# A change to a kernel

A Trainium2 kernel in Tile for eight cores. Each change is traced through the code before it is run; then its result is given, and at the end why.

## The inputs

From the reference program:

~~~python
kernel_name = 'mk_decoder_postln_d1_seqx_r8_d3d1ed'
~~~

The reference program's inputs, by name, type and shape, before any split over the cores:

~~~text
x: bfloat16 [64, 64, 256]
ctx_2048: bfloat16 [64, 64, 256]
L0_attn_qkv_w: bfloat16 [768, 256]
L0_attn_qkv_b: bfloat16 [768]
L0_attn_out_w: bfloat16 [256, 256]
L0_attn_out_b: bfloat16 [256]
L0_attn_alibi_slopes: bfloat16 [16]
L0_xattn_Wh: bfloat16 [2, 128, 128]
L0_xattn_wg_w: bfloat16 [256, 256]
L0_xattn_wo_w: bfloat16 [256, 256]
L0_xattn_gn_gamma: bfloat16 [256]
L0_xattn_gn_beta: bfloat16 [256]
L0_ffn_gate_w: bfloat16 [64, 256]
L0_ffn_experts_w1: bfloat16 [64, 176, 256]
L0_ffn_experts_w2: bfloat16 [64, 256, 176]
L0_ffn_shared_gate_up: bfloat16 [704, 256]
L0_ffn_shared_down: bfloat16 [256, 352]
~~~

## The kernel

This version passes the check below. Parts that the changes do not touch are left out, as marked.

~~~python
import contextlib
import functools
import math
import ml_dtypes
import numpy as np
import concourse.bass as bass
import concourse.tile as tile
from concourse import mybir
from concourse.libnrt import ArmIdentity, get_dma_mask_from_physical
AXES = ("core_a", "core_b", "hbm")
BF = mybir.dt.bfloat16
F32 = mybir.dt.float32
ALU = mybir.AluOpType
ACT = mybir.ActivationFunctionType
AX = mybir.AxisListType
NEG = -1.0e9
def input_shard_spec():
    return {
        "x": (AXES, None, None),
        "ctx_2048": (AXES, None, None),
        "L0_ffn_experts_w1": (AXES, None, None),
        "L0_ffn_experts_w2": (AXES, None, None),
    }
def _tables():
# ... lines 25 to 33 left out
    on = np.zeros((128, 2, 32))
# ... lines 35 to 45 left out
    t2["later"] = np.tile(np.where((p[:, None] >= 64) & (idx_[None, :] < p[:, None] - 64), 1.0, 0.0), (1, 2))
    t2["wq"] = np.where((p[:, None] - 32) // 8 == 0, 1.0, np.tile(-idx_[None, :], (128, 2)))
# ... lines 48 to 56 left out
    D = np.where(expo[None] <= 0, gam[:, None, None] ** expo[None], 0.0)
    D = D / np.sqrt(D.sum(-1))[:, None, :] / math.sqrt(128.0)
# ... lines 59 to 70 left out
def kernel(tc, ins, outs):
    nc = tc.nc
    out = outs[0]
    GROUPS = [list(range(8))]
    tabs = _tables()
    dram = [nc.inline_tensor(tb, name="tbl%d" % i) for i, (tb, _) in enumerate(tabs)]
    with contextlib.ExitStack() as outer:
        cp = outer.enter_context(tc.sbuf_pool(name="const", bufs=1))
        wp = outer.enter_context(tc.sbuf_pool(name="work", bufs=2))
        early = contextlib.ExitStack()
        ep = early.enter_context(tc.sbuf_pool(name="early", bufs=1))
        early_ps = contextlib.ExitStack()
        pp = early_ps.enter_context(tc.psum_pool(name="ps", bufs=1))
        taken = iter([7, 6, 0, 1, 2, 3, 0, 1, 4, 5, 6, 7,
                      0, 1, 2, 3, 4, 5, 6, 7, 0, 1, 4, 5, 2, 3, 2, 4, 5, 6, 7, 3,
                      2, 3, 0, 1, 6, 4, 5, 2, 3, 2, 6, 7, 0, 1, 2, 3,
                      4, 5, 0, 1, 2, 3, 0, 6, 7, 1, 2, 4, 5])
        def ps(dt=F32):
            return pp.tile([128, 512 if dt == F32 else 1024], dt, name="ps", tag="b%d" % next(taken))
        def pw(dt=F32):
            return [ps(dt), ps(dt)]
        nc.scalar.preload_act_table_set("natural_log_exp_and_others")
        wall = cp.tile([128, 8, 5888], BF, name="wall")
        sall = cp.tile([128, 8, 64], F32, name="sall")
        x_sb = ep.tile([128, 4, 256], BF, name="x_sb", tag="g7")
        nc.sync.dma_start(out=x_sb[:], in_=ins["x"][:, :, :].rearrange("b (s t) d -> (b s) t d", t=4))
        Ts = [(cp if i in (0, 2, 3) else ep).tile([128, tb.shape[1]], BF if i < 3 else F32, name="T%d" % i) for i, (tb, _) in enumerate(tabs)]
        TO = {n: (i, a, b) for i, (_, o) in enumerate(tabs) for n, (a, b) in o.items()}
        def tb_(n):
            i, a, b = TO[n]
            return Ts[i][:, a:b]
        nc.scalar.dma_start(out=Ts[0][:], in_=dram[0][:, :])
        wqkv = ep.tile([128, 6, 256], BF, name="wqkv", tag="g12")
        nc.sync.dma_start(out=wqkv[:], in_=ins["L0_attn_qkv_w"][:, :].rearrange("(c p) h -> p c h", p=128))
        slop = ep.tile([128, 16], BF, name="slop")
        nc.scalar.dma_start(out=slop[:], in_=ins["L0_attn_alibi_slopes"][:].rearrange("(o n) -> o n", o=1).broadcast_to([128, 16]))
        rows = ep.tile([6, 128], BF, name="rows")
        nc.scalar.dma_start(out=rows[:], in_=ins["L0_attn_qkv_b"][:].rearrange("(m p) -> m p", p=128))
        nc.sync.dma_start(out=Ts[3][:], in_=dram[3][:, :])
        sl24 = ep.tile([56, 2], BF, name="sl24")
        nc.scalar.dma_start(out=sl24[32:56, :], in_=ins["L0_attn_alibi_slopes"][:].rearrange("(g n r) -> g n r", g=1, r=2).broadcast_to([3, 8, 2]))
        nc.sync.dma_start(out=Ts[1][:], in_=dram[1][:, :])
        RmX = ep.tile([128, 2, 128], BF, name="RmX")
        i1, a1, b1 = TO["later"]
        for hf in range(2):
            nc.sync.dma_start(out=RmX[:, hf, :], in_=dram[1][:, a1:b1])
        orow = ep.tile([1, 256], BF, name="orow")
        nc.sync.dma_start(out=orow[:], in_=ins["L0_attn_out_b"][:].rearrange("(o n) -> o n", o=1))
        outw = ep.tile([128, 2, 256], BF, name="outw")
        nc.sync.dma_start(out=outw[:], in_=ins["L0_attn_out_w"][:, :].rearrange("(c p) h -> p c h", p=128))
        gate = ep.tile([64, 256], BF, name="gate")
        nc.sync.dma_start(out=gate[:], in_=ins["L0_ffn_gate_w"][:, :])
        ctx_sb = ep.tile([128, 4, 256], BF, name="ctx_sb")
        nc.sync.dma_start(out=ctx_sb[:], in_=ins["ctx_2048"][:, :, :].rearrange("(t b) s d -> (b s) t d", b=2))
        wh = ep.tile([128, 2, 128], BF, name="wh")
        nc.sync.dma_start(out=wh[:], in_=ins["L0_xattn_Wh"][:, :, :].rearrange("h d e -> d h e"))
        w1a = ep.tile([128, 8, 256], BF, name="w1a", tag="g4")
        w1b = ep.tile([96, 4, 256], BF, name="w1b")
        w1d = ins["L0_ffn_experts_w1"]
        nc.sync.dma_start(out=w1a[:], in_=w1d[:, 0:128, :].rearrange("a i h -> i a h"))
        for e2 in range(2):
            nc.scalar.dma_start(out=w1b[48 * e2:48 * e2 + 48], in_=w1d[e2::2, 128:176, :].rearrange("a i h -> i a h"))
        w2n = cp.tile([128, 2, 8, 176], BF, name="w2n", tag="g6")
        for c in range(2):
            nc.sync.dma_start(out=w2n[:, c, :, :], in_=ins["L0_ffn_experts_w2"][:, c * 128:(c + 1) * 128, :].rearrange("a p i -> p a i"))
        wg = ep.tile([128, 2, 256], BF, name="wg")
        nc.sync.dma_start(out=wg[:], in_=ins["L0_xattn_wg_w"][:, :].rearrange("(c p) h -> p c h", p=128))
        wo = ep.tile([128, 2, 256], BF, name="wo")
        nc.sync.dma_start(out=wo[:], in_=ins["L0_xattn_wo_w"][:, :].rearrange("(c p) h -> p c h", p=128))
        gnb = ep.tile([128, 2, 256], BF, name="gnb")
        nc.sync.dma_start(out=gnb[:, 0, :], in_=ins["L0_xattn_gn_gamma"][:].rearrange("(o n) -> o n", o=1).broadcast_to([128, 256]))
        nc.sync.dma_start(out=gnb[:, 1, :], in_=ins["L0_xattn_gn_beta"][:].rearrange("(o n) -> o n", o=1).broadcast_to([128, 256]))
        sgu = cp.tile([128, 2, 3, 256], BF, name="sgu")
# ... lines 144 to 147 left out
        sdn = cp.tile([128, 2, 352], BF, name="sdn")
# ... lines 149 to 151 left out
        ones = cp.tile([1, 128], BF, name="ones")
        nc.vector.memset(ones[:], 1.0)
        onec = cp.tile([128, 1], BF, name="onec")
        nc.vector.memset(onec[:], 1.0)
        vP = ep.tile([128, 4, 8, 64], BF, name="vP", tag="g5")
        nc.gpsimd.memset(vP[:], 0.0)
        eps = cp.tile([128, 2], F32, name="eps")
        nc.gpsimd.memset(eps[:, 0:1], 1e-5)
        nc.gpsimd.memset(eps[:, 1:2], 1e-3)
        mhalf = cp.tile([128, 1], F32, name="mhalf")
        nc.gpsimd.memset(mhalf[:], -0.5)
        ev = [0]
        latest = {}
        def evac(out_ap, in_ap, eng=None):
            ev[0] += 1
            e = eng or ("v" if ev[0] % 2 else "s")
            latest[e] = nc.vector.tensor_copy(out_ap, in_ap) if e == "v" else nc.scalar.copy(out_ap, in_ap)
        def trans(dst, s):
            np_ = s.shape[0]
            nc.tensor.transpose(dst, s, ident[0:np_, 0:np_])
        order = contextlib.ExitStack()
        order.enter_context(tc.manual_schedule(engines={mybir.EngineType.PE}))
        warm = ep.tile([128, 512], BF, name="warm", tag="g2")
# ... lines 175 to 178 left out
        def keep_clock(dst, n, src):
            for _ in range(n):
                nc.tensor.matmul(dst, lhsT=ident, rhs=src, start=True, stop=True, skip_group_check=True)
        xT = ep.tile([128, 2, 512], BF, name="xT", tag="g8")
# ... lines 183 to 187 left out
        wqT = ep.tile([128, 2, 6, 128], BF, name="wqT", tag="g14")
# ... lines 189 to 199 left out
        bcol = ep.tile([128, 6], F32, name="bcol")
        nc.vector.tensor_copy(bcol[:], t[:, 0:6])
        bvc = ep.tile([128, 2], BF, name="bvc")
        nc.vector.tensor_copy(bvc[:], t[:, 4:6])
        qbs = ep.tile([128, 2, 2], F32, name="qbs")
        nc.vector.tensor_tensor(qbs[:], bcol[:, 0:2].unsqueeze(2).to_broadcast([128, 2, 2]),
                                tb_("par").unsqueeze(1).to_broadcast([128, 2, 2]), ALU.mult)
        qE = ep.tile([128, 2, 8, 2, 64], BF, name="qE", tag="g3")
        kT = ep.tile([128, 2, 512], BF, name="kT", tag="g11")
# ... lines 209 to 227 left out
        wmine = cp.tile([128, 5888], BF, name="wmine", tag="g0")
        wm1 = wmine[:, 0:2816].rearrange("p (m n) -> p m n", m=4)
        wm2 = wmine[:, 2816:5888].rearrange("p (m n) -> p m n", m=4)
        nc.gpsimd.memset(wm2[:, :, 512:768], 0.0)
        def weights1(g, e_, one):
            m2 = slice(2 * g, 2 * g + 2)
            for hc in range(2):
                t = one(BF)
                for a in range(4):
                    trans(t[:, a * 128:(a + 1) * 128], w1a[:, 4 * g + a, hc * 128:(hc + 1) * 128])
                for m in range(2):
                    trans(t[:, 512 + m * 96:608 + m * 96], w1b[:, 2 * g + m, hc * 128:(hc + 1) * 128])
                evac(wm1[:, m2, hc * 352:hc * 352 + 256], t[:, 0:512].rearrange("p (m n) -> p m n", m=2), e_[hc])
                evac(wm1[:, m2, hc * 352 + 256:hc * 352 + 352], t[:, 512:704].rearrange("p (m n) -> p m n", m=2), e_[hc])
                yield
        def send_w(sem, *cols, after=None):
            for lo, hi in cols:
                cc.remote_dma_broadcast_einops(wall[:, :, lo:hi], wmine[:, lo:hi], remote_sem=cc.sems[sem], repeat="R p f -> S p R f")
                if after is not None:
                    tc.add_manual_dep(cc.last_trigger.ins, after.ins.name, mybir.DependencyInfo(mybir.DependencyClass.Sync, mybir.DependencyReason.DATA), reason="rank loads first")
            cc.wait_inc(cc.sems[sem], 16 * len(cols), acquire=[wall[:, :, lo:hi] for lo, hi in cols])
        def weights2(g, e_, one):
            m2 = slice(2 * g, 2 * g + 2)
            t0, t1 = one(BF), one(BF)
            for a in range(4):
                for c in range(2):
                    trans(t0[:, (a * 2 + c) * 128:(a * 2 + c + 1) * 128], w2n[:, c, 4 * g + a, 0:128])
            for m in range(2):
                for c in range(2):
                    for e2 in range(2):
                        nc.tensor.transpose(t1[64 * e2:64 * e2 + 48, m * 256 + c * 128:m * 256 + (c + 1) * 128], w2n[:, c, 4 * g + 2 * m + e2, 128:176],
                                            ident, tile_position=(0, 64 * e2))
            yield
            for m in range(2):
                evac(wm2[:, 2 * g + m, 0:512], t0[:, m * 512:(m + 1) * 512], e_[0])
            for e2 in range(2):
                P = slice(64 * e2, 64 * e2 + 48)
                evac(wm2[P, m2, 512:768], t1[P, 0:512].rearrange("p (m n) -> p m n", m=2), e_[1])
            yield
        biasS = ep.tile([128, 4, 2, 64], BF, name="biasS")
        tmpS = ep.tile([128, 4, 2, 64], F32, name="tmpS", tag="g13")
        slv = slop[:].rearrange("p (c j r) -> p j c r", c=2, j=4)
        with tc.high_priority(), tc.issue_after(latest["wq"].ins):
            for pr, eng in ((0, nc.vector), (1, nc.gpsimd)):
                P = slice(64 * pr, 64 * pr + 64)
# ... lines 273 to 275 left out
        P = slice(32, 56)
        v32 = ep.tile([56, 2, 64], F32, name="v32")
        lo32 = ep.tile([56, 2, 64], F32, name="lo32")
        hi = ep.tile([56, 2, 64], BF, name="hi")
# ... lines 280 to 284 left out
        for hf in range(2):
            nc.gpsimd.tensor_tensor(RmX[P, hf, :].rearrange("p (r q) -> p r q", r=2), v32[P], lo32[P], ALU.add)
        mneg = ep.tile([128, 2, 4, 2, 4], BF, name="mneg")
        def scores(bh, jjs, banks_):
            tv = {jj: bk.rearrange("p (c b k) -> p c b k", c=2, b=4) for jj, bk in zip(jjs, banks_)}
            for jj in jjs:
                nc.tensor.matmul(tv[jj], lhsT=ident, rhs=biasS[:, jj, :, :].unsqueeze(2).to_broadcast([128, 2, 4, 64]), start=True, stop=False, skip_group_check=True)
            yield
            for c in range(2):
                for b4 in range(4):
                    b = bh * 4 + b4
                    for jj in jjs:
                        rp = slice(32 * jj, 32 * jj + 32)
                        nc.tensor.matmul(tv[jj][:, c, b4, :], lhsT=qE[rp, c, b].rearrange("p r q -> p (r q)"), rhs=kT[rp, c, b * 64:(b + 1) * 64],
                                         start=False, stop=True, skip_group_check=True, tile_position=(32 * jj, 0))
            for jj in jjs:
                nc.vector.tensor_reduce(mneg[:, bh, jj], tv[jj], axis=AX.X, op=ALU.max, negate=True)
            yield
        PT = ep.tile([128, 4, 2, 2, 2, 2, 64], BF, name="PT", tag="g2")
        selm = tb_("selm").rearrange("p (j c b n) -> p j c b n", j=4, c=2, b=2)
        def scores_t(hf):
            tt_ = [ps() for jj in range(4)]
            for c in range(2):
                for b2 in range(2):
                    for bp in range(2):
                        b = hf * 4 + b2 * 2 + bp
                        for jj in range(4):
                            rp = slice(32 * jj, 32 * jj + 32)
                            o = tt_[jj][64 * bp:64 * bp + 64, (c * 2 + b2) * 128:(c * 2 + b2 + 1) * 128]
                            nc.tensor.matmul(o, lhsT=kT[rp, c, b * 64:(b + 1) * 64], rhs=qE[rp, c, b].rearrange("p r q -> p (r q)"),
                                             start=c == 0 and b2 == 0, stop=False, skip_group_check=True, tile_position=(32 * jj, 64 * bp))
            return tt_
        def row_max(hf):
            mt = ps(BF)
            nc.tensor.transpose(mt[0:32, 0:128], mneg[:, hf].rearrange("p j c b -> p (j c b)"), ident)
            with tc.high_priority():
                evac(RmX[0:32, hf, :], mt[0:32, 0:128], "s")
        def soft(hf, tt_, jjs=range(4)):
            for jj in jjs:
                for c in range(2):
                    for b2 in range(2):
                        nc.tensor.matmul(tt_[jj][:, (c * 2 + b2) * 128:(c * 2 + b2 + 1) * 128], lhsT=selm[:, jj, c, b2, :], rhs=RmX[:, hf, :], start=False, stop=True, skip_group_check=True)
                nc.scalar.activation(PT[:, jj, hf].rearrange("p c b r q -> p (c b r q)"), tt_[jj][:], ACT.Exp)
        y = cp.tile([128, 4, 256], BF, name="y")
        cctx = tc.collective(replica_groups=GROUPS, shared_outs=[wall[:], sall[:]], sems=5)
        cc = cctx.__enter__()
        sc0 = scores(0, range(4), [ps()[:] for jj in range(4)])
        next(sc0)
        next(sc0)
        wqv = wqT[:].rearrange("p c m n -> p c (m n)")
        t = pw()
        for tt in range(4):
# ... lines 337 to 339 left out
        vv = vP[:].rearrange("p (a b) j (r e d) -> p a b j r e d", a=2, r=2, e=2)
# ... lines 341 to 344 left out
        oT = ep.tile([128, 2, 8, 64], BF, name="oT", tag="g10")
        onesP = tb_("onesP").rearrange("p (r n) -> p r n", r=2)
        def pv_half(hf, banks_):
            db = [bk[:, 0:256] for bk in banks_]
            ob = [bk[:, 256:512] for bk in banks_]
            for par_ in range(2):
                for jj in range(4):
                    for bp in range(2):
                        P = slice(64 * bp, 64 * bp + 64)
                        nc.tensor.matmul(db[bp][32 * jj:32 * jj + 32].rearrange("p (f q) -> p f q", f=4),
                                         lhsT=onesP[P, par_, :],
                                         rhs=PT[P, jj, hf, :, :, par_, :].rearrange("p c b q -> p (c b) q"),
                                         start=par_ == 0, stop=False, skip_group_check=True, tile_position=(64 * bp, 32 * jj))
            for c in range(2):
                for b2 in range(2):
                    for par_ in range(2):
                        for jj in range(4):
                            for bp in range(2):
                                P = slice(64 * bp, 64 * bp + 64)
                                nc.tensor.matmul(ob[bp][32 * jj:32 * jj + 32, (c * 2 + b2) * 64:(c * 2 + b2 + 1) * 64],
                                                 lhsT=vP[P, hf * 2 + b2, c * 4 + jj, par_ * 32:par_ * 32 + 32],
                                                 rhs=PT[P, jj, hf, c, b2, par_, :],
                                                 start=c == 0 and b2 == 0 and par_ == 0, stop=False, skip_group_check=True, tile_position=(64 * bp, 32 * jj))
            for bp in range(2):
                rc = wp.tile([128, 256], F32, name="rc")
                nc.scalar.activation(rc[:], db[bp], ACT.Ln)
                nc.scalar.activation(rc[:], rc[:], ACT.Exp, scale=-1.0)
                nc.vector.tensor_tensor(oT[:, :, bass.ds(hf * 4 + bp, 2, 2), :], ob[bp].rearrange("p (c b q) -> p c b q", c=2, b=2),
                                        rc[:].rearrange("p (c b q) -> p c b q", c=2, b=2), ALU.mult)
        st0 = scores_t(0)
        sc1 = scores(1, [0, 1], [w[:] for w in pw()])
        next(sc1)
        next(sc1)
        row_max(0)
        sc2 = scores(1, [2, 3], [w[:] for w in pw()])
        next(sc2)
        next(sc2)
        soft(0, st0)
        st1 = scores_t(1)
        row_max(1)
        soft(1, st1)
        cT = ep.tile([128, 2, 512], BF, name="cT", tag="g12")
        whT = ep.tile([128, 2, 128], BF, name="whT")
        for c in range(2):
            t = ps(BF)
            for tt in range(4):
                trans(t[:, tt * 128:(tt + 1) * 128], ctx_sb[:, tt, c * 128:(c + 1) * 128])
            trans(t[:, 512:640], wh[:, c, :])
            evac(cT[:, c], t[:, 0:512], "v")
            evac(whT[:, c], t[:, 512:640], "v")
        pv_half(0, pw())
        w1 = weights1(0, "vv", ps)
        next(w1)
        pv_half(1, pw())
        owT = ep.tile([128, 2, 256], BF, name="owT")
        gT = cp.tile([128, 2, 64], BF, name="gT")
        t = ps(BF)
        for c in range(2):
            for m in range(2):
                trans(t[:, (c * 2 + m) * 128:(c * 2 + m + 1) * 128], outw[:, m, c * 128:(c + 1) * 128])
        for hc in range(2):
            trans(t[:, 512 + hc * 64:576 + hc * 64], gate[:, hc * 128:(hc + 1) * 128])
        nc.vector.tensor_copy(owT[:].rearrange("p c n -> p (c n)"), t[:, 0:512])
        nc.vector.tensor_copy(gT[:].rearrange("p c (m r e) -> p c m r e", m=4, r=8), t[:, 512:640].rearrange("p (c r m e) -> p c m r e", c=2, r=8, m=4))
        next(w1)
        send_w(0, (0, 1408))
        t = ps()
        for c in range(2):
            nc.tensor.matmul(t[0:1, 0:256], lhsT=bvc[:, c:c + 1], rhs=owT[:, c, :], start=c == 0, stop=False, skip_group_check=True)
        nc.tensor.matmul(t[0:1, 0:256], lhsT=ones[:, 0:1], rhs=orow[:], start=False, stop=True, skip_group_check=True)
        brow = ep.tile([1, 256], BF, name="brow")
        nc.vector.tensor_copy(brow[:], t[0:1, 0:256])
        zb = [ps(), ps()]
# ... lines 418 to 421 left out
        K1 = ep.tile([128, 2, 512], BF, name="K1", tag="g14")
        for h in range(2):
            t = ps()
            nc.tensor.matmul(t[:], lhsT=wh[:, h, :], rhs=cT[:, h], start=True, stop=True)
            evac(K1[:, h], t[:], "s")
        oTf = oT[:].rearrange("p c b q -> p c (b q)")
        def half_stats(pieces, e, nm):
            n = len(pieces)
            mv = wp.tile([128, n, 2], F32, name="mv" + nm)
            for i in range(n):
                st = wp.tile([128, 6], F32, name="st")
                nc.vector.bn_stats(st[:], pieces[i])
                nc.vector.bn_aggr(mv[:, i, :], st[:])
            r = wp.tile([128, n], F32, name="rstd" + nm)
            nc.scalar.activation(r[:], mv[:, :, 1], ACT.Ln, bias=eps[:, e:e + 1])
            nc.scalar.activation(r[:], r[:], ACT.Exp, scale=-0.5)
            return mv, r
        def normalize(dst, srcs, mv, r, engs, nm):
            if "s" in engs:
                m = wp.tile([128, 2], F32, name="nmr" + nm)
                nc.vector.scalar_tensor_tensor(m[:], mv[:, :, 0], -1.0, r[:], ALU.mult, ALU.mult)
            for i in range(2):
                if engs[i] == "v":
                    nc.vector.tensor_scalar(dst[i], srcs[i], mv[:, i, 0:1], r[:, i:i + 1], ALU.subtract, ALU.mult)
                else:
                    latest["n"] = nc.scalar.activation(dst[i], srcs[i], ACT.Identity, bias=m[:, i:i + 1], scale=r[:, i:i + 1])
# ... lines 448 to 450 left out
        K2 = ep.tile([128, 2, 512], BF, name="K2", tag="g3")
        t_k2 = pw()
        for h in range(2):
            nc.tensor.matmul(t_k2[h][:], lhsT=whT[:, h, :], rhs=K1[:, h], start=True, stop=True)
        for h in range(2):
            evac(K2[:, h], t_k2[h][:], "s")
        w2 = weights2(0, "ss", ps)
        next(w2)
        keep_clock(t_k2[0][:], 3, cT[:, 0])
        x1b = ep.tile([128, 4, 256], BF, name="x1b")
# ... lines 461 to 466 left out
        x1T = ep.tile([128, 2, 4, 2, 64], BF, name="x1T", tag="g9")
        tx = [ps(BF), ps(BF)]
        for tt in range(2):
# ... lines 470 to 478 left out
        smine = ep.tile([128, 64], F32, name="smine")
# ... lines 480 to 488 left out
        w_sent = cc.last_trigger.ins
        cc.wait_inc(cc.sems[4], 16, acquire=[sall[:]], block_collective=True)
        Wga = ep.tile([128, 4, 256], BF, name="Wga", tag="g5")
        Wgm = ep.tile([128, 4, 256], BF, name="Wgm", tag="g3")
        Wbt = ep.tile([128, 4, 256], BF, name="Wbt", tag="g14")
# ... lines 494 to 501 left out
        V = ep.tile([128, 2, 512], BF, name="V", tag="g13")
# ... lines 503 to 507 left out
        for bh in range(2):
            evac(V[:, bh], t[bh][:], "vs"[bh])
        with tc.issue_after(w_sent):
            nc.gpsimd.tensor_tensor(Wbt[:], Wga[:], gnb[:, 1, :].unsqueeze(1).to_broadcast([128, 4, 256]), ALU.mult)
        for _ in weights1(1, "ss", ps):
            pass
        send_w(2, (1408, 2816))
        w2 = weights2(1, "ss", ps)
        next(w2)
        next(w2)
        early_ps.close()
        pa = outer.enter_context(tc.psum_pool(name="pa", bufs=1, reuse_waits="tile"))
        pr = outer.enter_context(tc.psum_pool(name="pr", bufs=4, reuse_waits="tile"))
        mid = contextlib.ExitStack()
        pc = mid.enter_context(tc.psum_pool(name="pc", bufs=1, reuse_waits="tile"))
        banks, turn = [pr] * 4, [0]
        def rot(dt=F32):
            turn[0] += 1
            pool = banks[turn[0] % len(banks)]
            return pool.tile([128, 512 if dt == F32 else 1024], dt, name="rot", tag="rot")
        ssum = ep.tile([128, 64], F32, name="ssum")
# ... lines 529 to 531 left out
        AT = ep.tile([128, 64], BF, name="AT")
        sneg = ep.tile([128, 64], F32, name="sneg")
# ... lines 534 to 536 left out
        ob = pc.tile([128, 2, 2, 2, 128], F32, name="ob")
        for g in range(2):
            for bh in range(2):
                for h in range(2):
                    P = slice(64 * h, 64 * h + 64)
                    nc.tensor.matmul(ob[64 * bh:64 * bh + 64, h, g], lhsT=AT[P, :], rhs=V[P, bh, g * 256:(g + 1) * 256], start=g == 0, stop=True, skip_group_check=True, tile_position=(64 * h, 64 * bh))
        sguT = cp.tile([128, 2, 2, 352], BF, name="sguT")
        sdT = cp.tile([128, 3, 256], BF, name="sdT")
        tsg = []
        def shared_w1(*hcs):
            for hc in hcs:
                t = rot(BF)
                for g in range(2):
                    for k in range(3):
                        n = 128 if k < 2 else 96
                        trans(t[:, g * 352 + k * 128:g * 352 + k * 128 + n], sgu[0:n, g, k, hc * 128:(hc + 1) * 128])
                tsg.append(t)
        def shared_w2():
            t = rot(BF)
            tv = t[:, 0:768].rearrange("p (k h) -> p k h", k=3)
            for k in range(3):
                n = 128 if k < 2 else 96
                for c in range(2):
                    trans(tv[0:n, k, c * 128:(c + 1) * 128], sdn[:, c, k * 128:k * 128 + n])
            nc.scalar.copy(sdT[:, 0:2], tv[:, 0:2])
            nc.scalar.copy(sdT[0:96, 2], tv[0:96, 2])
        G = ep.tile([128, 4, 256], BF, name="G", tag="g11")
        dg = ep.tile([128, 4, 128], BF, name="dg", tag="Rm")
# ... lines 565 to 569 left out
        GT = ep.tile([128, 2, 2, 4, 64], BF, name="GT", tag="g8")
        GTf = GT[:].rearrange("p c h b s -> p c (h b s)")
        x2b = cp.tile([128, 4, 256], BF, name="x2b")
        x2T = cp.tile([128, 2, 2, 2, 128], BF, name="x2T")
        zt = [pa.tile([128, 256], F32, name="z", tag="acc%d" % i) for i in range(2)]
        zs = [z[:] for z in zt]
        keep_clock(zs[0], 5, cT[:, 0, 0:256])
        mid.close()
        pr2 = outer.enter_context(tc.psum_pool(name="pr2", bufs=2, reuse_waits="tile"))
        gts = []
        for c in range(2):
# ... lines 581 to 593 left out
        for i in range(2):
            zt.append(pr2.tile([128, 512], F32, name="rot", tag="rot"))
            zs.append(zt[-1][:, 0:256])
            nc.tensor.matmul(zs[2 + i], lhsT=ident, rhs=x1b[:, 2 + i, :], start=True, stop=False, skip_group_check=True)
        def z_out(t):
            for c in range(2):
                nc.tensor.matmul(zs[t], lhsT=GTf[:, c, t::4], rhs=wo[:, c, :], start=False, stop=c == 1, skip_group_check=True)
# ... lines 601 to 611 left out
        comb = cp.tile([128, 4, 64], BF, name="comb")
        mk = cp.tile([128, 4, 64], BF, name="mk")
        rk = cp.tile([128, 4, 64], BF, name="rk")
        cmax = cp.tile([1, 2, 32], F32, name="cmax")
        dp = outer.enter_context(tc.tile_pool(name="scratch", bufs=1, space=bass.MemoryType.DRAM))
        rts = [dp.tile([128, 2, 128], BF, name="rt%d" % g) for g in range(2)]
        lts, nms, m8s, ees, sms, rtb = {}, {}, {}, {}, {}, {}
        def x2_t(g):
            t = rot(BF)
            for c in range(2):
                for i in range(2):
                    trans(t[:, (c * 2 + i) * 128:(c * 2 + i + 1) * 128], x2b[:, 2 * g + i, c * 128:(c + 1) * 128])
            with tc.issue_after(latest["mk"].ins) if g else contextlib.nullcontext():
                evac(x2T[:, g].rearrange("p c i n -> p (c i n)"), t[:, 0:512], "v")
        def logits(g):
# ... lines 627 to 631 left out
            m8s[g] = m8 = wp.tile([128, 2, 8], F32, name="m8")
            for i in range(2):
                nc.vector.max(m8[:, i, :], lg[:, i])
            nm = wp.tile([128, 2], F32, name="nm8")
# ... lines 636 to 638 left out
        def exps(g):
            lg, m8, nm = lts[g], m8s[g], nms[g]
            ees[g] = ee = wp.tile([128, 2, 64], F32, name="ee")
            sms[g] = sm = wp.tile([128, 2], F32, name="sm")
            e6 = wp.tile([128, 6], F32, name="e6")
            for i in range(2):
                nc.scalar.activation(ee[:, i], lg[:, i], ACT.Exp, bias=nm[:, i:i + 1])
                latest["e"] = nc.scalar.activation(e6[:], m8[:, i, 0:6], ACT.Exp, bias=nm[:, i:i + 1], accum_out=sm[:, i:i + 1])
        def ranks(g):
            mkf = mk[:, 2 * g:2 * g + 2].rearrange("p i e -> p (i e)")
            rtb[g] = rt = rot()
            nc.tensor.matmul(rt[:, 0:128], lhsT=tb_("tri"), rhs=mkf, start=True, stop=True, skip_group_check=True)
            nc.tensor.matmul(rt[:, 128:256], lhsT=mkf, rhs=tb_("tri"), start=False, stop=True, skip_group_check=True)
            nc.tensor.matmul(rt[0:1, 256:384], lhsT=onec[:], rhs=mkf, start=False, stop=True, skip_group_check=True)
            nc.vector.tensor_copy(rk[:, 2 * g:2 * g + 2].rearrange("p i e -> p (i e)"), rt[:, 0:128])
        def weights(g):
            rc6 = wp.tile([128, 2], F32, name="rc6")
            nc.vector.reciprocal(rc6[:], sms[g][:])
            for i in range(2):
                nc.vector.scalar_tensor_tensor(comb[:, 2 * g + i], ees[g][:, i], rc6[:, i:i + 1], mk[:, 2 * g + i], ALU.mult, ALU.mult)
        def publish(g):
            RT = wp.tile([128, 2, 128], BF, name="RT")
            nc.scalar.copy(RT[:, 0, :], rtb[g][:, 128:256])
            ct = rot(BF)
            trans(ct[:, 0:128], comb[:, 2 * g:2 * g + 2].rearrange("p i e -> p (i e)"))
            nc.vector.tensor_copy(RT[:, 1, :], ct[:, 0:128])
            nc.sync.dma_start(out=rts[g][:], in_=RT[:])
            nc.vector.tensor_reduce(cmax[:, g, :], rtb[g][0:1, 256:384].rearrange("p (i s e) -> p s i e", i=2, e=2), axis=AX.XY, op=ALU.max)
# ... lines 667 to 669 left out
        w1v = wall[:, :, 0:2816].rearrange("p r (m n) -> p r m n", m=4)
        w2v = wall[:, :, 2816:5888].rearrange("p r (m n) -> p r m n", m=4)
        def build_sel(gr, rk_, x, sel=None, tiles=(0, 1)):
            g, q = gr
            if sel is None:
                sel = fp.tile([128, 2, 32, 16], BF, name="sel" + x, bufs=1 if x else 3)
            for i in tiles:
                nc.vector.tensor_tensor(sel[:, i], iota, rk_[:, 2 * g + i, 16 * q:16 * q + 16].unsqueeze(1).to_broadcast([128, 32, 16]), ALU.is_equal)
            return sel
        loads = []
        def load_ranks(gr, x):
            g, q = gr
            rb = fp.tile([128, 8, 2, 128], BF, name="rb" + x, bufs=1 if x else 3)
            src = rts[g][:].rearrange("(i q k j) w n -> q i k (j w n)", i=2, q=4, k=2)[q]
            for i in range(2):
                for k in range(2):
                    p = 64 * i + 32 * k
                    loads.append(nc.sync.dma_start(out=rb[p:p + 32].rearrange("p j w n -> p (j w n)"), in_=src[i, k].unsqueeze(0).to_broadcast([32, 2048])))
            return rb
        def sel_t(gr, rb, r, x):
            st = fp.tile([128, 8, 128], BF, name="selT" + x, bufs=1 if x else 2)
            nc.vector.scalar_tensor_tensor(st[:], rb[:, :, 0, :], slot[:, r:r + 1], rb[:, :, 1, :], ALU.is_equal, ALU.mult)
            return st
        def gather(gr, sel, x):
            g, q = gr
            xg = fp.tile([128, 2, 16, 2, 32], BF, name="xg" + x, bufs=1 if x else 2)
            for i in range(2):
                for hc in range(2):
                    t = rot()
                    nc.tensor.matmul(t[:], lhsT=x2b[:, 2 * g + i, hc * 128:(hc + 1) * 128], rhs=sel[:, i].rearrange("p s e -> p (s e)"), start=True, stop=True)
                    evac(xg[:, hc, :, i, :], t[:].rearrange("p (s e) -> p e s", s=32), "vs"[(hc + i) % 2])
            return xg
        def w_of(q, e):
            return w1v[:, e // 2, q, :]
        def w2_of(q, e):
            return w2v[:, e // 2, q, :]
        def up_main(gr, xg, x):
            q = gr[1]
            hA = fp.tile([128, 16, 64], BF, name="hA" + x, bufs=1 if x else 2)
            for half in range(2):
                t = rot()
                for k in range(8):
                    e = half * 8 + k
                    for hc in range(2):
                        o = hc * 352 + (e % 2) * 128
                        nc.tensor.matmul(t[:, k * 64:(k + 1) * 64], lhsT=w_of(q, e)[:, o:o + 128], rhs=xg[:, hc, e].rearrange("p i s -> p (i s)"),
                                         start=k == 0 and hc == 0, stop=hc == 1, skip_group_check=True)
                nc.scalar.activation(hA[:, half * 8:half * 8 + 8, :].rearrange("p e n -> p (e n)"), t[:], ACT.Silu)
            return hA
        def up_tail(gr, xg, x):
            q = gr[1]
            hB = fp.tile([128, 8, 64], BF, name="hB" + x, bufs=1 if x else 2)
            t = rot()
            for k in range(8):
                for hc in range(2):
                    for e2 in range(2):
                        o = hc * 352 + 256 + e2 * 48
                        n = min(64, 704 - o)
                        nc.tensor.matmul(t[64 * e2:64 * e2 + n, k * 64:(k + 1) * 64], lhsT=w_of(q, 2 * k)[:, o:o + n], rhs=xg[:, hc, 2 * k + e2].rearrange("p i s -> p (i s)"),
                                         start=k == 0 and hc == 0, stop=hc == 1, skip_group_check=True, tile_position=(0, 64 * e2))
            nc.scalar.activation(hB[:].rearrange("p e n -> p (e n)"), t[:], ACT.Silu)
            return hB
        def down(gr, hA, hB, x):
            q = gr[1]
            ys = fp.tile([128, 4, 2, 256], BF, name="ys" + x, bufs=1 if x else 2)
# ... lines 735 to 743 left out
            for kk in range(4):
                for kp in range(2):
                    for i in range(2):
                        for e2 in range(2):
                            k = kp * 4 + kk
                            p = 64 * i + 32 * kp
                            P = slice(64 * e2, 64 * e2 + 48)
# ... lines 751 to 756 left out
        def combine(gr, st, ys, last=False):
            g = gr[0]
            for j in range(8):
                for i in range(2):
                    P = slice(64 * i, 64 * i + 64)
                    nc.tensor.matmul(acc[i][:, g], lhsT=st[P, j, :], rhs=ys[P, j // 2, j % 2, :], start=False, stop=last and j == 7, skip_group_check=True, tile_position=(64 * i, 0))
        def routed(grs, rk_, r, x="", extra={}, after={}, late={}, last={}):
            sels, rbs = {}, {}
            def prep(n):
                if n < len(grs):
                    sels[n] = build_sel(grs[n], rk_, x)
            def prep2(n):
                if n < len(grs):
                    rbs[n] = load_ranks(grs[n], x)
# ... lines 771 to 799 left out
        hss = {}
        def shared_mm(g, k, p_):
            n = 128 if k < 2 else 96
            for gu in range(2):
                for hc in range(2):
                    nc.tensor.matmul(p_[0:n, gu * 256:(gu + 1) * 256], lhsT=sguT[:, hc, gu, k * 128:k * 128 + n], rhs=x2T[:, g, hc].rearrange("p i n -> p (i n)"),
                                     start=gu == 0 and hc == 0, stop=hc == 1, skip_group_check=True)
            return p_
        def shared_up(g, k, p_=None):
            n = 128 if k < 2 else 96
            p_ = p_ or shared_mm(g, k, rot())
            sg = fp.tile([128, 256], BF, name="sg")
            nc.scalar.activation(sg[0:n], p_[0:n, 0:256], ACT.Silu)
            hss[g, k] = hs_ = fp.tile([128, 256], BF, name="hs", bufs=3)
            nc.vector.tensor_tensor(hs_[0:n], sg[0:n], p_[0:n, 256:512], ALU.mult)
        def residual(g):
            for i in range(2):
                nc.tensor.matmul(acc[i][:, g], lhsT=ident, rhs=x2b[:, 2 * g + i, :], start=g == 0, stop=False, skip_group_check=True)
        def shared_down(g, k):
            n = 128 if k < 2 else 96
            for i in range(2):
                nc.tensor.matmul(acc[i][:, g], lhsT=hss[g, k][0:n, i * 128:(i + 1) * 128], rhs=sdT[0:n, k, :], start=False, stop=False, skip_group_check=True)
        early.close()
        fp = outer.enter_context(tc.sbuf_pool(name="ffn", bufs=2, reuse_waits="tile"))
        part = functools.partial
        def w_late():
            send_w(3, (4352, 5888), after=loads[-1])
        def up_down(ups, downs):
            for gk in downs:
                shared_down(*gk)
            for gk in ups:
                shared_up(*gk)
# ... lines 832 to 836 left out
        with tc.high_priority():
# ... lines 838 to 844 left out
            su = [shared_mm(0, 0, pa.tile([128, 512], F32, name="su", tag="acc0"))]
# ... lines 846 to 848 left out
            tl = wp.tile([128, 1], BF, name="tl")
            with tc.issue_after(latest["e"].ins):
                tli = nc.scalar.activation(tl[:], ees[1][:, 1, 0:1], ACT.Silu)
            su.append(shared_mm(0, 1, pa.tile([128, 512], F32, name="su", tag="acc1")))
            ranks(1)
        weights(0)
        def mid1():
            publish(0)
            weights(1)
        def mid2():
            with tc.issue_after(tli.ins):
                for k in range(2):
                    shared_up(0, k, su[k])
            acc.extend(pa.tile([128, 2, 256], F32, name="acc%d" % i, tag="acc%d" % i) for i in range(2))
        acc = []
        yall = cp.tile([128, 8, 1024], BF, name="yall", tag="g0")
# ... lines 865 to 869 left out
        over = cp.tile([1, 32], F32, name="over")
        nc.vector.tensor_tensor(over[:], cmax[:, 0], cmax[:, 1], ALU.max)
        c1 = cp.tile([1, 1], F32, name="c1")
        nc.vector.tensor_reduce(c1[:], over[:], axis=AX.X, op=ALU.max)
        ci = cp.tile([1, 2], mybir.dt.int32, name="ci")
        nc.vector.tensor_copy(ci[:, 0:1], c1[:])
        call = nc.values_load(ci[:, 0:1], min_val=0, max_val=128)
        with tc.If(call > 32, preferred_fallthrough_block=False):
            past = fp.tile([1, 32], F32, name="past", bufs=1)
# ... lines 879 to 883 left out
            with tc.For_i(0, turns) as _:
                t8 = fp.tile([1, 8], F32, name="t8", bufs=1)
                i8 = fp.tile([1, 8], mybir.dt.uint32, name="i8", bufs=1)
                nc.vector.max(t8[:], over[:])
                nc.vector.max_index(i8[:], t8[:], over[:])
                p_ = nc.values_load(i8[:, 0:1], min_val=0, max_val=31)
                base = (p_ % 8) * 5888
                o1 = nc.s_assert_within(base + (p_ // 8) * 704, 0, 7 * 5888 + 3 * 704)
                o2 = nc.s_assert_within(base + (p_ // 8) * 768 + 2816, 2816, 7 * 5888 + 3 * 768 + 2816)
                wx = fp.tile([128, 1472], BF, name="wx", bufs=1)
                nc.vector.tensor_copy(wx[:, 0:704], wf[:, bass.ds(o1, 704)])
                nc.vector.tensor_copy(wx[:, 704:1472], wf[:, bass.ds(o2, 768)])
                for e2 in range(2):
                    P = slice(64 * e2, 64 * e2 + 48)
                    xh = fp.tile([128, 2, 512], BF, name="xh", bufs=1)
# ... lines 899 to 905 left out
                    wv = fp.tile([128, 4, 1], F32, name="wv", bufs=1)
                    nc.vector.scalar_tensor_tensor(wv[:], rk[:, :, bass.ds(p_ * 2 + e2, 1)], -96.0, comb[:, :, bass.ds(p_ * 2 + e2, 1)], ALU.is_ge, ALU.mult)
                    yo = fp.tile([128, 4, 256], BF, name="yo", bufs=1)
# ... lines 909 to 916 left out
        def ln3(g, on_act):
            mv = wp.tile([128, 2, 2], F32, name="mv3")
            r = wp.tile([128, 2], F32, name="rstd3")
            for i in range(2):
                st = wp.tile([128, 6], F32, name="st3")
# ... lines 922 to 929 left out
            m = wp.tile([128, 1], F32, name="nmr3")
# ... lines 931 to 933 left out
        def send(g, go, wait):
            H = slice(512 * g, 512 * g + 512)
            for arm in tc.SwitchCoreId([mybir.EngineType.Pool], n=128):
# ... lines 937 to 939 left out
                for t in go:
                    T = slice(256 * t, 256 * t + 256)
                    cc.remote_dma(yall[:, rank, T], y[:, t, :], remote_sem=cc.sems[g], pid=dst.pnc, routing_id=dst.rid,
                                  dma_engine_mask=get_dma_mask_from_physical(arm.pa.phys, dst.phys))
                if rank == 0 and wait:
                    total = 2 * sum(bin(get_dma_mask_from_physical(c.pa.phys, dst.phys)).count("1") for c in chip)
                    cc.wait_inc(cc.sems[g], total, acquire=[yall[:, :, H]])
            if wait:
                nc.sync.dma_start(out=ov[:, :, 2 * g:2 * g + 2, :].rearrange("p r t d -> p r (t d)"), in_=yall[:, :, H])
        with tc.collective(replica_groups=GROUPS, shared_outs=[yall[:]], sems=2) as cc:
# ... lines 950 to 958 left out
~~~

## The check

Each version is built for the chip and then run in the instruction-level simulator with its race detector on. The run must end, and the outputs must be finite and agree with the reference within bounds. A version can fail by a data race, a semaphore race, a deadlock, NaN or inf, wrong values, a read of memory that it has not written, or a refusal by the build. The simulator fills memory that was never written with NaN and refuses most reads of bytes that still belong to an earlier tile. Tile gives a tile its slot at its first write; tiles of one tag take their slots in the order in which the code first writes them, while other ready work may be reordered; a deadlock over slots is found when the kernel is built.

## Change 1, to the kernel above

~~~diff
--- before.py
+++ after.py
@@ -81,10 +81,10 @@
         ep = early.enter_context(tc.sbuf_pool(name="early", bufs=1))
         early_ps = contextlib.ExitStack()
         pp = early_ps.enter_context(tc.psum_pool(name="ps", bufs=1))
-        taken = iter([7, 6, 0, 1, 2, 3, 0, 1, 4, 5, 6, 7,
-                      0, 1, 2, 3, 4, 5, 6, 7, 0, 1, 4, 5, 2, 3, 2, 4, 5, 6, 7, 3,
-                      2, 3, 0, 1, 6, 4, 5, 2, 3, 2, 6, 7, 0, 1, 2, 3,
-                      4, 5, 0, 1, 2, 3, 0, 6, 7, 1, 2, 4, 5])
+        taken = iter([0, 1, 2, 3, 4, 5, 2, 3, 6, 7, 1, 0,
+                      2, 3, 4, 5, 6, 7, 1, 0, 2, 3, 6, 7, 4, 5, 4, 5, 6, 7, 1, 0, 4,
+                      5, 2, 3, 4, 5, 6, 7, 1, 0, 4, 5, 2, 3, 6, 7,
+                      1, 0, 2, 3, 4, 5, 2, 6, 7, 1, 0, 3, 4])
         def ps(dt=F32):
             return pp.tile([128, 512 if dt == F32 else 1024], dt, name="ps", tag="b%d" % next(taken))
         def pw(dt=F32):
@@ -226,7 +226,7 @@
                 else:
                     nc.scalar.activation(kT[:, c, :], t[:], ACT.Identity, bias=bcol[:, 3:4])
         wmine = cp.tile([128, 5888], BF, name="wmine", tag="g0")
-        wm1 = wmine[:, 0:2816].rearrange("p (m n) -> p m n", m=4)
+        wm1 = wmine[:, 0:2816].rearrange("p (h m n) -> p h m n", h=2, m=4)
         wm2 = wmine[:, 2816:5888].rearrange("p (m n) -> p m n", m=4)
         nc.gpsimd.memset(wm2[:, :, 512:768], 0.0)
         def weights1(g, e_, one):
@@ -237,8 +237,8 @@
                     trans(t[:, a * 128:(a + 1) * 128], w1a[:, 4 * g + a, hc * 128:(hc + 1) * 128])
                 for m in range(2):
                     trans(t[:, 512 + m * 96:608 + m * 96], w1b[:, 2 * g + m, hc * 128:(hc + 1) * 128])
-                evac(wm1[:, m2, hc * 352:hc * 352 + 256], t[:, 0:512].rearrange("p (m n) -> p m n", m=2), e_[hc])
-                evac(wm1[:, m2, hc * 352 + 256:hc * 352 + 352], t[:, 512:704].rearrange("p (m n) -> p m n", m=2), e_[hc])
+                evac(wm1[:, hc, m2, 0:256], t[:, 0:512].rearrange("p (m n) -> p m n", m=2), e_[hc])
+                evac(wm1[:, hc, m2, 256:352], t[:, 512:704].rearrange("p (m n) -> p m n", m=2), e_[hc])
                 yield
         def send_w(sem, *cols, after=None):
             for lo, hi in cols:
@@ -318,7 +318,7 @@
             mt = ps(BF)
             nc.tensor.transpose(mt[0:32, 0:128], mneg[:, hf].rearrange("p j c b -> p (j c b)"), ident)
             with tc.high_priority():
-                evac(RmX[0:32, hf, :], mt[0:32, 0:128], "s")
+                evac(RmX[0:32, hf, :], mt[0:32, 0:128], "sv"[hf])
         def soft(hf, tt_, jjs=range(4)):
             for jj in jjs:
                 for c in range(2):
@@ -326,7 +326,7 @@
                         nc.tensor.matmul(tt_[jj][:, (c * 2 + b2) * 128:(c * 2 + b2 + 1) * 128], lhsT=selm[:, jj, c, b2, :], rhs=RmX[:, hf, :], start=False, stop=True, skip_group_check=True)
                 nc.scalar.activation(PT[:, jj, hf].rearrange("p c b r q -> p (c b r q)"), tt_[jj][:], ACT.Exp)
         y = cp.tile([128, 4, 256], BF, name="y")
-        cctx = tc.collective(replica_groups=GROUPS, shared_outs=[wall[:], sall[:]], sems=5)
+        cctx = tc.collective(replica_groups=GROUPS, shared_outs=[wall[:], sall[:]], sems=6)
         cc = cctx.__enter__()
         sc0 = scores(0, range(4), [ps()[:] for jj in range(4)])
         next(sc0)
@@ -366,7 +366,7 @@
                                                  rhs=PT[P, jj, hf, c, b2, par_, :],
                                                  start=c == 0 and b2 == 0 and par_ == 0, stop=False, skip_group_check=True, tile_position=(64 * bp, 32 * jj))
             for bp in range(2):
-                rc = wp.tile([128, 256], F32, name="rc")
+                rc = wp.tile([128, 256], F32, name="rc", bufs=4)
                 nc.scalar.activation(rc[:], db[bp], ACT.Ln)
                 nc.scalar.activation(rc[:], rc[:], ACT.Exp, scale=-1.0)
                 nc.vector.tensor_tensor(oT[:, :, bass.ds(hf * 4 + bp, 2, 2), :], ob[bp].rearrange("p (c b q) -> p c b q", c=2, b=2),
@@ -380,22 +380,12 @@
         next(sc2)
         next(sc2)
         soft(0, st0)
+        w1 = weights1(0, "vv", ps)
+        next(w1)
+        send_w(0, (0, 704))
         st1 = scores_t(1)
         row_max(1)
         soft(1, st1)
-        cT = ep.tile([128, 2, 512], BF, name="cT", tag="g12")
-        whT = ep.tile([128, 2, 128], BF, name="whT")
-        for c in range(2):
-            t = ps(BF)
-            for tt in range(4):
-                trans(t[:, tt * 128:(tt + 1) * 128], ctx_sb[:, tt, c * 128:(c + 1) * 128])
-            trans(t[:, 512:640], wh[:, c, :])
-            evac(cT[:, c], t[:, 0:512], "v")
-            evac(whT[:, c], t[:, 512:640], "v")
-        pv_half(0, pw())
-        w1 = weights1(0, "vv", ps)
-        next(w1)
-        pv_half(1, pw())
         owT = ep.tile([128, 2, 256], BF, name="owT")
         gT = cp.tile([128, 2, 64], BF, name="gT")
         t = ps(BF)
@@ -406,24 +396,32 @@
             trans(t[:, 512 + hc * 64:576 + hc * 64], gate[:, hc * 128:(hc + 1) * 128])
         nc.vector.tensor_copy(owT[:].rearrange("p c n -> p (c n)"), t[:, 0:512])
         nc.vector.tensor_copy(gT[:].rearrange("p c (m r e) -> p c m r e", m=4, r=8), t[:, 512:640].rearrange("p (c r m e) -> p c m r e", c=2, r=8, m=4))
-        next(w1)
-        send_w(0, (0, 1408))
+        pv_half(0, pw())
+        cT = ep.tile([128, 2, 512], BF, name="cT", tag="g12")
+        whT = ep.tile([128, 2, 128], BF, name="whT")
+        def ctx_t(c):
+            t = ps(BF)
+            for tt in range(4):
+                trans(t[:, tt * 128:(tt + 1) * 128], ctx_sb[:, tt, c * 128:(c + 1) * 128])
+            trans(t[:, 512:640], wh[:, c, :])
+            evac(cT[:, c], t[:, 0:512], "v")
+            evac(whT[:, c], t[:, 512:640], "v")
+        ctx_t(0)
         t = ps()
         for c in range(2):
             nc.tensor.matmul(t[0:1, 0:256], lhsT=bvc[:, c:c + 1], rhs=owT[:, c, :], start=c == 0, stop=False, skip_group_check=True)
         nc.tensor.matmul(t[0:1, 0:256], lhsT=ones[:, 0:1], rhs=orow[:], start=False, stop=True, skip_group_check=True)
         brow = ep.tile([1, 256], BF, name="brow")
         nc.vector.tensor_copy(brow[:], t[0:1, 0:256])
+        pv_half(1, pw())
+        ctx_t(1)
+        next(w1)
+        send_w(5, (1408, 2112))
         zb = [ps(), ps()]
         zs = [zb[t % 2][:, (t // 2) * 256:(t // 2 + 1) * 256] for t in range(4)]
         for g in range(2):
             nc.tensor.matmul(zb[g][:].rearrange("p (t d) -> p t d", t=2), lhsT=ident, rhs=x_sb[:, g::2, :], start=True, stop=False, skip_group_check=True)
             nc.tensor.matmul(zb[g][:], lhsT=ones[:], rhs=brow[:].unsqueeze(1).to_broadcast([1, 2, 256]), start=False, stop=False, skip_group_check=True)
-        K1 = ep.tile([128, 2, 512], BF, name="K1", tag="g14")
-        for h in range(2):
-            t = ps()
-            nc.tensor.matmul(t[:], lhsT=wh[:, h, :], rhs=cT[:, h], start=True, stop=True)
-            evac(K1[:, h], t[:], "s")
         oTf = oT[:].rearrange("p c b q -> p c (b q)")
         def half_stats(pieces, e, nm):
             n = len(pieces)
@@ -448,6 +446,11 @@
         for t in range(4):
             for c in range(2):
                 nc.tensor.matmul(zs[t], lhsT=oTf[:, c, t::4], rhs=owT[:, c], start=False, stop=c == 1, skip_group_check=True)
+        K1 = ep.tile([128, 2, 512], BF, name="K1", tag="g14")
+        for h in range(2):
+            t = ps()
+            nc.tensor.matmul(t[:], lhsT=wh[:, h, :], rhs=cT[:, h], start=True, stop=True)
+            evac(K1[:, h], t[:], "s")
         K2 = ep.tile([128, 2, 512], BF, name="K2", tag="g3")
         t_k2 = pw()
         for h in range(2):
@@ -667,7 +670,7 @@
         fp = None
         iota = tb_("iota").rearrange("p (s e) -> p s e", s=32)
         slot = tb_("slot")
-        w1v = wall[:, :, 0:2816].rearrange("p r (m n) -> p r m n", m=4)
+        w1v = wall[:, :, 0:2816].rearrange("p r (h m n) -> p r h m n", h=2, m=4)
         w2v = wall[:, :, 2816:5888].rearrange("p r (m n) -> p r m n", m=4)
         def build_sel(gr, rk_, x, sel=None, tiles=(0, 1)):
             g, q = gr
@@ -699,8 +702,8 @@
                     nc.tensor.matmul(t[:], lhsT=x2b[:, 2 * g + i, hc * 128:(hc + 1) * 128], rhs=sel[:, i].rearrange("p s e -> p (s e)"), start=True, stop=True)
                     evac(xg[:, hc, :, i, :], t[:].rearrange("p (s e) -> p e s", s=32), "vs"[(hc + i) % 2])
             return xg
-        def w_of(q, e):
-            return w1v[:, e // 2, q, :]
+        def w_of(q, e, hc):
+            return w1v[:, e // 2, hc, q, :]
         def w2_of(q, e):
             return w2v[:, e // 2, q, :]
         def up_main(gr, xg, x):
@@ -711,8 +714,8 @@
                 for k in range(8):
                     e = half * 8 + k
                     for hc in range(2):
-                        o = hc * 352 + (e % 2) * 128
-                        nc.tensor.matmul(t[:, k * 64:(k + 1) * 64], lhsT=w_of(q, e)[:, o:o + 128], rhs=xg[:, hc, e].rearrange("p i s -> p (i s)"),
+                        o = (e % 2) * 128
+                        nc.tensor.matmul(t[:, k * 64:(k + 1) * 64], lhsT=w_of(q, e, hc)[:, o:o + 128], rhs=xg[:, hc, e].rearrange("p i s -> p (i s)"),
                                          start=k == 0 and hc == 0, stop=hc == 1, skip_group_check=True)
                 nc.scalar.activation(hA[:, half * 8:half * 8 + 8, :].rearrange("p e n -> p (e n)"), t[:], ACT.Silu)
             return hA
@@ -723,9 +726,8 @@
             for k in range(8):
                 for hc in range(2):
                     for e2 in range(2):
-                        o = hc * 352 + 256 + e2 * 48
-                        n = min(64, 704 - o)
-                        nc.tensor.matmul(t[64 * e2:64 * e2 + n, k * 64:(k + 1) * 64], lhsT=w_of(q, 2 * k)[:, o:o + n], rhs=xg[:, hc, 2 * k + e2].rearrange("p i s -> p (i s)"),
+                        o = hc * 1408 + q * 352 + 256 + e2 * 48
+                        nc.tensor.matmul(t[64 * e2:64 * e2 + 64, k * 64:(k + 1) * 64], lhsT=wall[:, k, o:o + 64], rhs=xg[:, hc, 2 * k + e2].rearrange("p i s -> p (i s)"),
                                          start=k == 0 and hc == 0, stop=hc == 1, skip_group_check=True, tile_position=(0, 64 * e2))
             nc.scalar.activation(hB[:].rearrange("p e n -> p (e n)"), t[:], ACT.Silu)
             return hB
@@ -888,10 +890,12 @@
                 nc.vector.max_index(i8[:], t8[:], over[:])
                 p_ = nc.values_load(i8[:, 0:1], min_val=0, max_val=31)
                 base = (p_ % 8) * 5888
-                o1 = nc.s_assert_within(base + (p_ // 8) * 704, 0, 7 * 5888 + 3 * 704)
+                o1 = nc.s_assert_within(base + (p_ // 8) * 352, 0, 7 * 5888 + 3 * 352)
+                o3 = nc.s_assert_within(base + (p_ // 8) * 352 + 1408, 1408, 7 * 5888 + 3 * 352 + 1408)
                 o2 = nc.s_assert_within(base + (p_ // 8) * 768 + 2816, 2816, 7 * 5888 + 3 * 768 + 2816)
                 wx = fp.tile([128, 1472], BF, name="wx", bufs=1)
-                nc.vector.tensor_copy(wx[:, 0:704], wf[:, bass.ds(o1, 704)])
+                nc.vector.tensor_copy(wx[:, 0:352], wf[:, bass.ds(o1, 352)])
+                nc.vector.tensor_copy(wx[:, 352:704], wf[:, bass.ds(o3, 352)])
                 nc.vector.tensor_copy(wx[:, 704:1472], wf[:, bass.ds(o2, 768)])
                 for e2 in range(2):
                     P = slice(64 * e2, 64 * e2 + 48)
~~~

### Trace

1. The hunks in order.
   - `taken`: the PSUM tag sequence b0..b7 is rewritten.
   - `wm1`: the view of `wmine[:, 0:2816]` goes from (m n) to (h m n), with h=2, m=4, n=352.
   - `weights1`: the evacuations target `wm1[:, hc, m2, ...]`.
   - `row_max`: the engine is "s" for hf 0 and "v" for hf 1.
   - `sems=6`.
   - `rc` gets `bufs=4`.
   - `weights1(0)` starts after `soft(0, st0)`, with `send_w(0, (0, 704))`.
   - `cT`/`whT` become `ctx_t(0)` and `ctx_t(1)`; `pv_half` moves around owT and brow.
   - `send_w(5, (1408, 2112))` is added.
   - `K1` moves below the zs matmuls.
   - `w1v`, `w_of`, `up_main` and `up_tail` index by h.
   - The overflow loop copies two 352-column pieces through `o1` and `o3`.

2. `taken` length. Old rows hold 12+20+16+13 = 61; new rows hold 12+21+15+13 = 61. The moved blocks make the same number of `ps()` calls: two in w1, two in ctx, four in pv, one each for owT and brow, two in zb, two in K1. The iterator does not run out through the change.

3. Do the new tags hang? If the 12 entries of the first row precede sc0, which fits the printed calls, the rest reads as follows.
   - sc0 2,3,4,5; t 6,7; st0 1,0,2,3; sc1 6,7; row_max 4; sc2 5,4; w1 5.
   - st1 6,7,1,0; row_max 4; owT 5; pv0 2,3; ctx 4; brow 5; pv1 6,7; ctx 1; w1 0; zb 4,5; K1 2,3; k2 6,7.
   - w1 on b5 needs sc2's first bank, which the second `next(sc2)` has reduced. st1 on 1,0 needs `soft(0)`'s Exp, whose matmuls were issued earlier. zb on 4,5 needs the ctx and brow evacuations, both earlier.
   - K1 on 2,3 needs the `rc`/`oT` reads of pv0, and k2 on 6,7 needs those of pv1. Neither waits on a later PE instruction. No cycle is visible; hidden `ps()` calls in the first row do not change these releases.

4. Operands of the moved code.
   - `evac(RmX[0:32, 1, :], ..., "v")` is a VectorE read of PSUM into SBUF, which the Trainium skill's PSUM page allows.
   - `brow` still reads `owT`, written before it. `K1` reads `cT[:, h]` and `wh`; `cT` is complete after `ctx_t(1)`, printed earlier. `K2` comes after K1.
   - `cT` keeps tag g12 after wqkv, and K1 keeps g14 after wqT and before `Wbt`. These close on the printed order.

5. `rc` goes from 2 to 4 buffers of 256 × 4 B = 1 KiB, so 2 KiB of growth per partition. The total cannot be formed from the printed lines; growth is small.

6. Semaphores: index 5 is the last of six. Sem 0 and sem 5 each carry one range, so each wait is 16 × 1 = 16. Sem 2 also has one range. The counts agree with the increments of one broadcast each.

7. Who fills `wmine` under the new view? Row (h, m) starts at h·1408 + m·352.
   - `weights1(0)`: m2 = 0:2, hc 0 writes 0..704, hc 1 writes 1408..2112.
   - `weights1(1)`: m2 = 2:4, hc 0 writes 704..1408, hc 1 writes 2112..2816.
   - Locally all 2816 columns are written.

8. Who fills `wall`? The sends after the change:
   - `send_w(0, (0, 704))` after hc 0 of group 0: right columns.
   - `send_w(5, (1408, 2112))` after hc 1 of group 0: right columns.
   - After `weights1(1, "ss", ps)` stands `send_w(2, (1408, 2816))`, which no hunk touches. It carries 1408..2112 again, plus 2112..2816.
   - Before the change the w1 half was covered as (0, 1408) and (1408, 2816). Now the w1 union is 0..704 and 1408..2816. Columns 704..1408 are missing.

9. Does another line send 704..1408? `w_late` sends `(4352, 5888)`. The left-out lines 480 to 488 stand right before `w_sent`, before `weights1(1)` is traced at all. No hunk touches them, and in the passing version 704..1408 was already covered by sem 0. No printed write to `wall`, memset included, reaches these columns, and `wall` is a `bufs=1` const tile written only by the broadcasts.

10. Who reads 704..1408? `w_of(q, e, hc)` returns `w1v[:, e // 2, hc, q, :]`, columns hc·1408 + q·352. For hc 0:
    - q=0: 0..352, written. q=1: 352..704, written.
    - q=2: 704..1056, never written. q=3: 1056..1408, never written.

    `up_main` on the first expert of q=2 takes `lhsT=w_of(2, 0, 0)[:, 0:128]`, which is `wall[:, 0, 704:832]`. The grs list is left out, but `load_ranks` divides the experts into q=4, so q=2 and q=3 hold real experts.

11. `up_tail`: o = hc·1408 + q·352 + 256 + e2·48, 64 wide.
    - q=1, hc=0, e2=1: 656..720, so 704..720 is unwritten too, before q=2 is reached.
    - q=3, hc=1, e2=1: 2768..2832 runs 16 columns into the w2 area, in bounds of 5888. Only output rows 48..63 take these columns, and `down` uses 48 rows per half (`slice(64 * e2, 64 * e2 + 48)`), so the spill into written columns is harmless.

12. The overflow loop: `o1` reads base + m·352 and `o3` adds 1408, highest end 7·5888 + 1056 + 1408 + 352, in bounds. With p_//8 of 2 or 3 it would also read the unwritten columns, only if `call > 32`.

13. The doubled range: 1408..2112 of each peer is written by the sem 5 broadcast and again by the sem 2 broadcast. Does anything order the two? The Trainium skill's DMA page says DMAs through one engine are not ordered in their writes, and that only the full completion count shows landing. The sender's own sem 5 count speaks of arrivals at the sender, not at the peer. A write-after-write race on equal data is therefore possible. The sem 4 exchange with `block_collective=True` stands between them and may or may not order them; hidden lines decide, so this stays possible and not certain.

14. Ranking. The read of `wall[:, :, 704:1408]` by the expert matmuls is certain on every schedule: no increment, wait or transfer covers those bytes. The duplicated broadcast is a possible race. The unwritten bytes are NaN in the simulator, so a report as NaN is the nearest alternative wording of the same fault. The forecast is a failure by a read of `wall` columns that no core ever writes.

Verdict before the run: it reads memory that it has not written, or goes out of bounds (chance of passing: 3 in 100).

### Result

The version failed with a data race.

~~~text
concourse.bass_interp.WorkerRaceCondition: Worker process crashed during simulation: 1 (exit code 1), 2 (exit code 1), 3 (exit code 1), 4 (exit code 1), 5 (exit code 1), 6 (exit code 1), 7 (exit code 1), 8 (exit code 1)
Worker 1 raised bass_rust.RaceCondition: Multi-core race on wall_107: prior op issued by core 5, current op issued by core 5 (detected on core 0)
WRITE(wall_107) without proper synchronization with prior op WRITE(wall_107) that updates collective_5_88 to 4, but this WRITE only waited on collective_5_88 >= 0.
Prior Instruction I-725 :  PL RemoteDMABroadcastHostgenTriggerAnt wait:S[DVE_88]>=37 out=[dt.bfloat16@wall_107_set+1408:[[47104, 128], [5888, 8], [1, 704]]] in=[dt.bfloat16@wmine_245_set+1408:[[5888, 128], [1, 704]]] contiguous_bytes=1408 remote_sem=106 remote_sem_name=collective_5_88 local_sem_update=SyncUpdate(sync_type='semaphore', id=123, ant_name='DMAHOSTGEN2_88', update_mode='sem-add-imm', update_value=16, update_reg=None) src_stride_d=0 src_stride_i=262144 src_stride_j=0 dst_stride_s=11776 dst_stride_i=262144 dst_stride_j=0 dim_i=128 dim_j=1 dst_shared=False cce=0 cce_dtype=0 replica_gr [cut]
Current Instruction I-904 :  PL RemoteDMABroadcastHostgenTriggerAnt wait:S[Activation_88]>=50 out=[dt.bfloat16@wall_107_set+1408:[[47104, 128], [5888, 8], [1, 1408]]] in=[dt.bfloat16@wmine_245_set+1408:[[5888, 128], [1, 1408]]] contiguous_bytes=2816 remote_sem=103 remote_sem_name=collective_2_88 local_sem_update=SyncUpdate(sync_type='semaphore', id=122, ant_name='DMAHOSTGEN1_88', update_mode='sem-add-imm', update_value=16, update_reg=None) src_stride_d=0 src_stride_i=262144 src_stride_j=0 dst_stride_s=11776 dst_stride_i=262144 dst_stride_j=0 dim_i=128 dim_j=1 dst_shared=False cce=0 cce_dtype=0 [cut]
Prior Instruction Traceback:
File "kernel.py", line 419, in kernel
send_w(5, (1408, 2112))
File "kernel.py", line 245, in send_w
cc.remote_dma_broadcast_einops(wall[:, :, lo:hi], wmine[:, lo:hi], remote_sem=cc.sems
~~~

## Trying a fix

Steps 8 and 13 found this. I-725, `send_w(5, (1408, 2112))`, and I-904, `send_w(2, (1408, 2816))`, both write 1408..2112 of `wall`; the latter waited on `collective_5_88 >= 0`. Sending group 1's ranges, 704..1408 and 2112..2816, on sem 2 ends the overlap and closes step 8's gap.

~~~diff
--- before.py
+++ after.py
@@ -515,5 +515,5 @@
         for _ in weights1(1, "ss", ps):
             pass
-        send_w(2, (1408, 2816))
+        send_w(2, (704, 1408), (2112, 2816))
         w2 = weights2(1, "ss", ps)
         next(w2)
~~~

The w1 ranges now meet without overlap: 0..704, 1408..2112, 704..1408 and 2112..2816. Each matches a half that `weights1` has filled before its send. Sem 2 now gains 32 from eight senders over two broadcasts, and `send_w` computes 16 × 2 with both ranges acquired. For the new PSUM order, the printed releases show no cycle. Chance of passing: 86 in 100.

The patched version passed the check.

The pass confirms that the split sends clear the reported race and that nothing behind it fails; the patched version was not run on a chip. It cures the overlap and step 8's gap in one line, adds no wait and keeps the whole new layout. It gives up the single group 1 transfer for two. The run does not show whether the overflow loop's copies through `o1` and `o3` were exercised, since they need `call > 32`.

## Why change 1 failed

The rule that decides the case: when two different send instructions write the same bytes remotely, the second needs an executed wait that shows the first has landed on the receiver. `cc.wait_inc` by default executes nothing; it declares a count of arrivals at this core, so it does not show a sender that its own write has landed at a peer. Before the change, (0, 1408) and (1408, 2816) were disjoint and needed no such order.

On a chip the reported race alone would be harmless, since `weights1(1)` writes only 704..1408 and 2112..2816 of `wm1` and both pushes carry equal bytes; there only the checker objects. The same line would still harm a run, because `w_of(q, e, 0)` for q 2 and 3 reads `wall` columns that were never sent (not run).

The trace in hindsight. Step 13 found the right pair but left it "possible and not certain", supposing that the sem 4 exchange "may or may not order them". The message settles it with `collective_5_88 >= 0`, and the printed lines agree: none makes core 0 wait for its sem 5 arrivals before it sends on sem 4, so `cc.wait_inc(cc.sems[4], 16, acquire=[sall[:]], block_collective=True)` does not show that core 5's sem 5 write has landed on core 0. The `wait_inc` in `send_w` carries no `block_collective`.

Step 14 then ranked the unsent columns first because their read is certain. It did not weigh order: the second send stands directly after `weights1(1)`, well before `up_main` reads the unsent columns, so the race is met first.

Steps 8 to 10 hold: the unsent 704..1408 is a real second fault, and the patched version sends those columns.

To carry over. When a change re-lays a buffer that several remote broadcasts send piece by piece, list every send's range: overlapping ranges need, between the two sends, an executed wait that shows the first has landed on the receiver, and gaps leave columns unsent.
